# A change to a kernel

A Trainium2 kernel in Tile for eight cores. Each change is traced through the code before it is run; then its result is given, and at the end why.

## The inputs

From the reference program:

~~~python
kernel_name = 'mk_prb_d1_jaxref_r8_d83dfd'
_drawn_inputs = setup_float32
def setup_float32(seed: int=0):
    np.random.seed(seed)
    _w = jnp.asarray
    def _L0_attn_setup():
        import jax, jax.numpy as jnp
        import numpy as np
        H = 32
        G = 8
        D = 128
        HID = 512
        THETA = 10000.0
        def _rope(x, pos):
            half = D // 2
            inv_freq = 1.0 / THETA ** (jnp.arange(0, half, dtype=jnp.float32) / half)
            ang = pos[:, None].astype(jnp.float32) * inv_freq[None, :]
            cos = jnp.cos(ang)[None, None]
            sin = jnp.sin(ang)[None, None]
            x1, x2 = (x[..., :half], x[..., half:])
            return jnp.concatenate([x1 * cos - x2 * sin, x1 * sin + x2 * cos], axis=-1)
        key = jax.random.key(0)
        ks = jax.random.split(key, 9)
        s = 0.02
        return {'hidden_states': jax.random.normal(ks[0], (1, 256, HID), jnp.float32), 'Wq': jax.random.normal(ks[1], (HID, H * D), jnp.float32) * s, 'bq': jnp.zeros((H * D,), jnp.float32), 'Wk': jax.random.normal(ks[2], (HID, G * D), jnp.float32) * s, 'bk': jnp.zeros((G * D,), jnp.float32), 'Wv': jax.random.normal(ks[3], (HID, G * D), jnp.float32) * s, 'bv': jnp.zeros((G * D,), jnp.float32), 'Wo': jax.random.normal(ks[4], (H * D, HID), jnp.float32) * s, 'bo': jnp.zeros((HID,), jnp.float32)}
    _L0_attn_in = _L0_attn_setup()
    def _L0_ffn_setup():
        import jax, jax.numpy as jnp
        import numpy as np
        ALPHA = 32
        R = 16
        SCALING = ALPHA / R
        key = jax.random.key(0)
        k1, k2, k3, k4 = jax.random.split(key, 4)
        B_, S, D = (4, 256, 512)
        H, r, O = (8, R, 512)
        x = jax.random.normal(k1, (B_, S, D), dtype=jnp.float32)
        A = jax.random.normal(k2, (H, r, D), dtype=jnp.float32) * 0.02
        Bm = jax.random.normal(k3, (H, O, r), dtype=jnp.float32) * 0.02
        Wr = jax.random.normal(k4, (H, D), dtype=jnp.float32) * 0.02
        br = jnp.zeros((H,), dtype=jnp.float32)
        return {'x': x, 'A': A, 'B': Bm, 'Wr': Wr, 'br': br}
    _L0_ffn_in = _L0_ffn_setup()
    _d = {'L0_attn_hidden_states': _L0_attn_in['hidden_states'], 'L0_attn_Wq': _L0_attn_in['Wq'], 'L0_attn_bq': _L0_attn_in['bq'], 'L0_attn_Wk': _L0_attn_in['Wk'], 'L0_attn_bk': _L0_attn_in['bk'], 'L0_attn_Wv': _L0_attn_in['Wv'], 'L0_attn_bv': _L0_attn_in['bv'], 'L0_attn_Wo': _L0_attn_in['Wo'], 'L0_attn_bo': _L0_attn_in['bo'], 'L0_ffn_A': _L0_ffn_in['A'], 'L0_ffn_B': _L0_ffn_in['B'], 'L0_ffn_Wr': _L0_ffn_in['Wr'], 'L0_ffn_br': _L0_ffn_in['br']}
    _x0 = _d['L0_attn_hidden_states']
    _d['L0_attn_hidden_states'] = jax.random.normal(jax.random.fold_in(jax.random.key(0), 1), (1, 1024, 512), dtype=_x0.dtype)
    del _x0
    return _d
def setup_float32(seed=0):
    import zlib
    import numpy as np
    out = dict(_drawn_inputs(seed))
    spreads = {'L0_attn_bq': (0.0, 0.8),
     'L0_attn_bk': (0.0, 0.8),
     'L0_attn_bv': (0.0, 0.1),
     'L0_attn_bo': (0.0, 0.1),
     'L0_ffn_br': (0.0, 0.1)}
    factors = {'L0_attn_Wq': 6.127, 'L0_attn_Wk': 5.973}
    for name, (base, spread) in spreads.items():
        noise = np.random.default_rng([zlib.crc32(name.encode()), seed]).standard_normal(out[name].shape)
        drawn = base * np.exp(spread * noise) if base else spread * noise
        out[name] = jnp.asarray(drawn.astype(out[name].dtype))
    for name, factor in factors.items():
        out[name] = (out[name] * factor).astype(out[name].dtype)
    return out
def setup_inputs():
    return {k: jnp.asarray(v).astype(jnp.bfloat16) for k, v in setup_float32(0).items()}
~~~

## The kernel

This version passes the check below.

~~~python
import numpy as np
import ml_dtypes
from concourse import mybir, bass
F32 = mybir.dt.float32
BF = mybir.dt.bfloat16
ACT = mybir.ActivationFunctionType
ALU = mybir.AluOpType
AX = mybir.AxisListType
ALL = ("core_a", "core_b", "hbm")
GROUPS = [list(range(8))]
S = 1024
HID = 512
D = 128
H = 4
KT = HID // 128
NT = S // 128
CW = HID // 8
EPS = 1e-5
SAFE_LO = 1e-30
SAFE_HI = 1e30
MASKED = -3.0e38
BLOCK = (2, 3)
def input_shard_spec():
    return {
        "L0_attn_Wq": (None, ALL),
        "L0_attn_bq": (ALL,),
        "L0_attn_Wk": (None, ALL),
        "L0_attn_bk": (ALL,),
        "L0_attn_Wv": (None, ALL),
        "L0_attn_bv": (ALL,),
        "L0_attn_Wo": (ALL, None),
        "L0_attn_bo": (ALL,),
        "L0_ffn_B": (None, ALL, None),
    }
def _tables():
    half = D // 2
    inv = (1.0 / 10000.0 ** (np.arange(half, dtype=np.float32) / half)).astype(np.float32)
    ang = inv[:, None] * np.arange(S, dtype=np.float32)[None, :]
    c, s = np.cos(ang), np.sin(ang)
    cos = np.concatenate([c, c], 0)
    sin = np.concatenate([s, -s], 0)
    return cos.astype(ml_dtypes.bfloat16), sin.astype(ml_dtypes.bfloat16)
def _consts():
    ident = np.eye(128, dtype=np.float32)
    return ident.astype(ml_dtypes.bfloat16)
def kernel(tc, ins, outs):
    nc = tc.nc
    x = ins["L0_attn_hidden_states"]
    out = outs[0]
    cos_np, sin_np = _tables()
    cos_d = nc.inline_tensor(cos_np, name="rope_cos")
    sin_d = nc.inline_tensor(sin_np, name="rope_sin")
    const_d = nc.inline_tensor(_consts(), name="pe_consts")
    pid = nc.sync.partition_id()
    with (
        tc.sbuf_pool(name="w", bufs=1) as wp,
        tc.sbuf_pool(name="st", bufs=2) as sp,
        tc.sbuf_pool(name="pp", bufs=24) as pp,
        tc.tile_pool(name="dp", bufs=2, space=bass.MemoryType.DRAM) as dp,
        tc.psum_pool(name="ps", bufs=3) as ps,
        tc.psum_pool(name="pm", bufs=3) as pm,
        tc.psum_pool(name="pc", bufs=1) as pc,
    ):
        warm = wp.tile([128, HID], BF, name="warm")
        nc.gpsimd.memset(warm[:], 0.0)
        epsc = wp.tile([128, 1], F32, name="epsc")
        nc.gpsimd.memset(epsc[:], EPS)
        wact = wp.tile([128, 1], F32, name="wact")
        nc.scalar.activation(wact[:], epsc[:], ACT.Abs_reciprocal_sqrt)
        v1 = wp.tile([128, NT, D + 1], BF, name="v1")
        nc.gpsimd.memset(v1[:, :, D:D + 1], 1.0)
        wps = ps.tile([128, HID], F32, name="wps", tag="s")
        def keep_warm(n):
            for _ in range(n):
                nc.tensor.matmul(wps[:], lhsT=warm[:, 0:128], rhs=warm[:], start=True, stop=True)
        cst = wp.tile([128, 128], BF, name="cst")
        ident = cst[:, 0:128]
        wk = wp.tile([128, KT, D], BF, name="wk")
        wv = wp.tile([128, KT, D], BF, name="wv")
        wq = wp.tile([128, KT, H * D], BF, name="wq")
        wo = wp.tile([128, H, HID], BF, name="wo")
        cos = wp.tile([128, S], BF, name="cos")
        sin = wp.tile([128, S], BF, name="sin")
        braw = wp.tile([8, D], BF, name="braw")
        xp = [wp.tile([128, 2, HID], BF, name=f"x{c}") for c in range(2)]
        xu = wp.tile([64, HID], BF, name="xu")
        xv2 = x[0].rearrange("(c t p) f -> c p t f", t=2, p=128)
        wqv = ins["L0_attn_Wq"][:, :].rearrange("(k p) n -> p k n", p=128)
        xo = wp.tile([128, NT, CW], BF, name="xo")
        a_raw = wp.tile([128, HID], BF, name="a_raw")
        wr_raw = wp.tile([8, HID], BF, name="wr_raw")
        b_raw = wp.tile([CW, 8, 16], BF, name="b_raw")
        bob = wp.tile([128, CW], BF, name="bob")
        brb = wp.tile([128, 8], BF, name="brb")
        def early_loads():
            nc.sync.dma_start(out=xp[0][:, 0], in_=xv2[0, :, 0])
            nc.scalar.dma_start(out=cst[:], in_=const_d[:, :])
            nc.sync.dma_start(out=xp[0][:, 1], in_=xv2[0, :, 1])
            nc.scalar.dma_start(out=wk[:], in_=ins["L0_attn_Wk"][:, :].rearrange("(k p) n -> p k n", p=128))
            nc.sync.dma_start(out=xp[1][:], in_=xv2[1])
            nc.sync.dma_start(out=wq[:, :, 0:256], in_=wqv[:, :, 0:256])
            nc.sync.dma_start(out=wq[:, :, 256:512], in_=wqv[:, :, 256:512])
            nc.gpsimd.dma_start(out=braw[4:5, :], in_=ins["L0_attn_bk"][:].rearrange("(h d) -> h d", d=D))
            nc.gpsimd.dma_start(out=braw[0:4, :], in_=ins["L0_attn_bq"][:].rearrange("(h d) -> h d", d=D))
            nc.gpsimd.dma_start(out=bvb[:], in_=ins["L0_attn_bv"][:].partition_broadcast(128))
            nc.gpsimd.dma_start(out=a_raw[:], in_=ins["L0_ffn_A"][:, :, :].rearrange("h r d -> (h r) d"))
            nc.sync.dma_start(out=xu[:], in_=x[0, bass.ds(pid * 64 + 512, 64), :])
            nc.sync.dma_start(out=wv[:], in_=ins["L0_attn_Wv"][:, :].rearrange("(k p) n -> p k n", p=128))
            nc.sync.dma_start(out=cos[:], in_=cos_d[:, :])
            nc.sync.dma_start(out=sin[:], in_=sin_d[:, :])
        def late_loads():
            nc.sync.dma_start(out=wo[:], in_=ins["L0_attn_Wo"][:, :].rearrange("(h p) n -> p h n", p=128))
            nc.sync.dma_start(out=wr_raw[:], in_=ins["L0_ffn_Wr"][:, :])
            nc.sync.dma_start(out=b_raw[:], in_=ins["L0_ffn_B"][:, :, :].rearrange("h o r -> o h r"))
            nc.sync.dma_start(out=xo[:], in_=x[0].rearrange("(i p) f -> p i f", p=128)[:, :, bass.ds(pid * CW, CW)])
            nc.sync.dma_start(out=bob[:], in_=ins["L0_attn_bo"][:].partition_broadcast(128))
            nc.sync.dma_start(out=brb[:], in_=ins["L0_ffn_br"][:].partition_broadcast(128))
        bcol = wp.tile([128, 8], F32, name="bcol")
        bvb = wp.tile([128, D], BF, name="bvb")
        def bias_columns():
            bt = pm.tile([128, 8], BF, name="bt", tag="m")
            nc.tensor.transpose(bt[:, 0:5], braw[0:5, :], ident[0:5, 0:5])
            nc.scalar.activation(bcol[:, 0:5], bt[:, 0:5], ACT.Copy)
        xns = {}
        xt = lambda t: xu[:] if t == "u" else xp[t // 2][:, t % 2, :]
        rows = lambda t: slice(0, 64) if t == "u" else slice(0, 128)
        xnTa = wp.tile([128, KT, S], BF, name="xnT")
        xnT = [xnTa[:, :, c * 256:c * 256 + 256] for c in range(4)]
        qkT = [wp.tile([128, H + 1, 256], BF, name=f"qkT{c}") for c in range(4)]
        lns = {}
        def bn(t):
            st = sp.tile([128, 6], F32, name="bst", tag="bst", bufs=5)
            nc.vector.bn_stats(st[rows(t)], xt(t))
            lns[t] = [st]
        def aggr(t):
            mv = sp.tile([128, 2], F32, name="mv", tag="mv", bufs=5)
            nc.vector.bn_aggr(mv[rows(t)], lns[t][0][rows(t)])
            rs = sp.tile([128, 1], F32, name="rs", tag="rs", bufs=5)
            nc.scalar.activation(rs[rows(t)], mv[rows(t), 1:2], ACT.Abs_reciprocal_sqrt, bias=epsc[rows(t)])
            lns[t] += [mv, rs]
        def norm(t):
            st, mv, rs = lns[t]
            xn = sp.tile([128, HID], BF, name="xn", tag="xn", bufs=5)
            nc.vector.tensor_scalar(xn[rows(t)], xt(t), mv[rows(t), 0:1], rs[rows(t)], op0=ALU.subtract, op1=ALU.mult)
            xns[t] = xn
        xuT = wp.tile([128, KT, 64], BF, name="xuT")
        def flip_upper():
            tp = pm.tile([128, KT, 64], BF, name="tu", tag="m")
            for k in range(KT):
                nc.tensor.transpose(tp[:, k, :], xns["u"][0:64, k * 128:(k + 1) * 128], ident[0:64, 0:64])
            nc.vector.tensor_copy(xuT[:], tp[:])
        def transpose_to(dst, xn, act=False, bank=None):
            if bank is None:
                tp = pm.tile([128, KT, 128], BF, name="tp", tag="m")
            else:
                tp = pc.tile([128, 2 * KT, 128], BF, name=f"tq{bank}", tag=f"c{bank}")[:, 0:KT]
            for k in range(KT):
                nc.tensor.transpose(tp[:, k, :], xn[:, k * 128:(k + 1) * 128], ident)
            if act:
                nc.scalar.activation(dst, tp[:], ACT.Copy)
            else:
                nc.vector.tensor_copy(dst, tp[:])
        def flip(t, xn, act):
            transpose_to(xnT[t // 2][:, :, (t % 2) * 128:(t % 2) * 128 + 128], xn, act, t % 2)
        groups = ((4, 0), (1, 2), (3,))
        rope_in = {}
        proj = {}
        def project_mm(c, gi, cols=slice(0, 256)):
            if c not in proj:
                proj[c] = [None] * 3, sp.tile([128, H + 1, 256], BF, name="qb", tag="qb", bufs=4)
            qs, qb = proj[c]
            if qs[gi] is None:
                if c == 3 and gi < 2:
                    qs[gi] = pc.tile([128, 2, 256], F32, name="q", tag=f"c{gi}")
                else:
                    qs[gi] = ps.tile([128, 2, 256], F32, name="q", tag="s")
            for n, u in enumerate(groups[gi]):
                w = wk if u == 4 else wq[:, :, u * D:(u + 1) * D]
                for k in range(KT):
                    nc.tensor.matmul(qs[gi][:, n, cols], lhsT=w[:, k, :], rhs=xnT[c][:, k, cols], start=k == 0, stop=k == KT - 1)
        def project_out_sb(c, gi):
            qs, qb = proj[c]
            for n, u in enumerate(groups[gi]):
                if c == 3 and gi > 0:
                    nc.vector.tensor_scalar(qb[:, u, :], qs[gi][:, n, :], bcol[:, u:u + 1], None, op0=ALU.add)
                else:
                    nc.scalar.activation(qb[:, u, :], qs[gi][:, n, :], ACT.Identity, bias=bcol[:, u:u + 1])
        def project_swap(c):
            qb = proj[c][1]
            sw = sp.tile([128, H + 1, 256], BF, name="sw", tag="sw", bufs=3)
            nc.sync.dma_start(out=sw[0:64], in_=qb[64:128])
            nc.sync.dma_start(out=sw[64:128], in_=qb[0:64])
            rope_in[c] = qb, sw
        def project(c, mid=None):
            for gi in range(3):
                project_mm(c, gi)
                project_out_sb(c, gi)
                if gi == 1 and mid:
                    mid()
            project_swap(c)
        def value_steps(c):
            vp = pm.tile([128, 2, D], F32, name="vp", tag="m")
            for a in range(2):
                for k in range(KT):
                    nc.tensor.matmul(vp[:, a], lhsT=xnT[c][:, k, a * 128:(a + 1) * 128], rhs=wv[:, k, :], start=k == 0, stop=k == KT - 1)
                if a == 0:
                    yield
            nc.vector.tensor_tensor(v1[:, 2 * c:2 * c + 2, 0:D], vp[:], bvb[:].unsqueeze(1).to_broadcast([128, 2, D]), op=ALU.add)
        def value(c):
            for _ in value_steps(c):
                pass
        ropes = {}
        def rope_cos(c, eng):
            qb = proj[c][1]
            ra = sp.tile([128, H + 1, 256], BF, name="ra", tag="ra")
            eng.tensor_tensor(ra[:], qb[:], table(cos, c), op=ALU.mult)
            ropes[c] = ra
        rope_out = {}
        def rope_rb(c):
            rope_out[c] = sp.tile([128, H + 1, 256], BF, name="rb", tag="rb")
            nc.vector.tensor_tensor(rope_out[c][:], rope_in[c][1][:], table(sin, c), op=ALU.mult)
        def rope_add(c):
            nc.vector.tensor_tensor(qkT[c][:], ropes[c][:], rope_out[c][:], op=ALU.subtract)
        def rope_sin(c):
            rope_rb(c)
            rope_add(c)
        def table(t, c):
            return t[:, c * 256:c * 256 + 256].unsqueeze(1).to_broadcast([128, H + 1, 256])
        scale = 1.0 / float(np.sqrt(D))
        probs = {}
        rall = wp.tile([128, NT, 2, 2], F32, name="rall")
        def score(i, j):
            s = ps.tile([128, 512], F32, name="s", tag="s")
            nc.tensor.matmul(s[:], lhsT=qkT[j // 2][:, 4, (j % 2) * 128:(j % 2) * 128 + 128], rhs=qkT[i // 2][:, 0:4, (i % 2) * 128:(i % 2) * 128 + 128], start=True, stop=True)
            p = pp.tile([128, H, 128], BF, name="p", tag="p")
            nc.scalar.activation(p[:].rearrange("p h q -> p (h q)"), s[:], ACT.Exp, scale=scale)
            if j == i:
                nc.gpsimd.affine_select(out=p[:], in_=p[:], pattern=[[0, H], [1, 128]], base=0, channel_multiplier=-1, compare_op=ALU.is_ge, fill=0.0)
            probs[i, j] = p
        ctx = {}
        def pv(i, h, j):
            if h == 0 and j == 0:
                ctx[i] = [pc.tile([128, 2, 256], F32, name=f"c{b}", tag=f"c{b}")[:, :, 0:D + 1] for b in range(2)]
            if i == NT - 1 and h == 3 and j == 0:
                ctx["h3"] = ps.tile([128, 2, 256], F32, name="c3", tag="s")[:, 0, 0:D + 1]
            dst = ctx["h3"] if i == NT - 1 and h == 3 else ctx[i][h // 2][:, h % 2, :]
            nc.tensor.matmul(dst, lhsT=probs[i, j][:, h, :], rhs=v1[:, j, :], start=j == 0, stop=j == i)
        ctn = {}
        ctT = {}
        def block_transpose(i):
            tr = sp.tile([128, 4, 32, H], BF, name="tr", tag="tr")
            nc.vector.transpose(tr[:].rearrange("p g c h -> p g h c"), ctn[i][:])
            ct = sp.tile([128, 4, 32 * H], BF, name="ctb", tag="ctb", bufs=3)
            scratch = dp.tile([4, 4, 32, 32 * H], BF, name="scratch", tag="scratch")
            nc.sync.dma_start(out=scratch[:].rearrange("g a r f -> (a r) g f"), in_=tr[:].rearrange("p g c h -> p g (c h)"))
            for g in range(4):
                nc.sync.dma_start(out=ct[32 * g:32 * g + 32], in_=scratch[g].rearrange("a r f -> r a f"))
            ctT[i] = ct[:].rearrange("p a (c h) -> p (a c) h", h=H)
        def normalise(i, b):
            c = ctx[i][b]
            r = rall[:, i, b]
            nc.vector.reciprocal(r, c[:, :, D])
            if i in BLOCK:
                if b == 0:
                    ctn[i] = sp.tile([128, 4, H, 32], BF, name="cnb", tag="cnb")
                nc.vector.tensor_tensor(
                    ctn[i][:, :, 2 * b:2 * b + 2, :].rearrange("p g h c -> p h g c"),
                    c[:, :, 0:D].rearrange("p h (g c) -> p h g c", g=4),
                    r.unsqueeze(2).unsqueeze(3).to_broadcast([128, 2, 4, 32]),
                    op=ALU.mult,
                )
                if b == 1:
                    block_transpose(i)
                return
            cn = sp.tile([128, 2, D], BF, name="cn", tag=f"cn{b}")
            nc.vector.tensor_tensor(cn[:], c[:, :, 0:D], r.unsqueeze(2).to_broadcast([128, 2, D]), op=ALU.mult)
            ctn[i, b] = cn
        def normalise_head(n):
            c = ctx[NT - 1][1][:, 0, :] if n == 0 else ctx["h3"]
            r = rall[:, NT - 1, 1, n:n + 1]
            nc.vector.reciprocal(r, c[:, D:D + 1])
            cn = sp.tile([128, D], BF, name="cnh", tag=f"cnh{n}")
            nc.vector.tensor_scalar(cn[:], c[:, 0:D], r, None, op0=ALU.mult)
            ctn["h", n] = cn
        def flip_head(n):
            tp = pm.tile([128, D], BF, name="ctp", tag="m")
            nc.tensor.transpose(tp[:], ctn["h", n][:], ident)
            ct = sp.tile([128, D], BF, name="cth", tag=f"cth{n}")
            nc.vector.tensor_copy(ct[:], tp[:])
            ctT["h", n] = ct
        def flip_ctx(i, b):
            tp = pm.tile([128, 2, D], BF, name="ctp", tag="m")
            for n in range(2):
                nc.tensor.transpose(tp[:, n, :], ctn[i, b][:, n, :], ident)
            ct = sp.tile([128, 2, D], BF, name="ct", tag=f"ct{b}")
            nc.vector.tensor_copy(ct[:], tp[:])
            ctT[i, b] = ct
        ops = {}
        def project_out(i, b):
            if b == 0:
                ops[i] = pm.tile([128, HID], F32, name="op", tag="m")
            for n in range(2):
                lhsT = ctT[i][:, :, 2 * b + n] if i in BLOCK else ctT[i, b][:, n, :]
                nc.tensor.matmul(ops[i][:], lhsT=lhsT, rhs=wo[:, 2 * b + n, :], start=b == 0 and n == 0, stop=b == 1 and n == 1)
            if b == 1:
                part = sp.tile([128, HID], BF, name="part", tag="part", bufs=3)
                nc.scalar.activation(part[:], ops[i][:], ACT.Copy)
                send(i, part)
        xoT = wp.tile([128, KT, 128], BF, name="xoT")
        def ffn_rows():
            nc.sync.dma_start(out=xoT[:], in_=xnTa[:, :, bass.ds(pid * 128, 128)])
        xb = wp.tile([128, NT, CW], F32, name="xb")
        def ffn_a():
            nc.gpsimd.tensor_tensor(xb[:], xo[:], bob[:].unsqueeze(1).to_broadcast([128, NT, CW]), op=ALU.add)
            wt = pm.tile([128, KT, 8], BF, name="wt", tag="m")
            for k in range(KT):
                nc.tensor.transpose(wt[:, k, :], wr_raw[:, k * 128:(k + 1) * 128], ident[0:8, 0:8])
            wrT = wp.tile([128, KT, 8], BF, name="wrT")
            nc.vector.tensor_copy(wrT[:], wt[:])
            return wrT
        aT = wp.tile([128, KT, 128], BF, name="aT")
        def ffn_at():
            tp = pm.tile([128, KT, 128], BF, name="ta", tag="m")
            for k in range(KT):
                nc.tensor.transpose(tp[:, k, :], a_raw[:, k * 128:(k + 1) * 128], ident)
            return (tp,)
        def ffn_at_out(tp):
            nc.scalar.activation(aT[:], tp[:], ACT.Copy)
        def ffn_b():
            bt2 = pm.tile([128, CW], BF, name="bt2", tag="m")
            nc.tensor.transpose(bt2[:], b_raw[:].rearrange("p h r -> p (h r)"), ident[0:CW, 0:CW])
            bT = wp.tile([128, CW], BF, name="bT")
            nc.scalar.activation(bT[:], bt2[:], ACT.Copy)
            return bT
        def ffn_c(wrT):
            lo = pm.tile([128, 256], F32, name="lo", tag="m")
            for k in range(KT):
                nc.tensor.matmul(lo[:, 128:136], lhsT=xoT[:, k, :], rhs=wrT[:, k, :], start=k == 0, stop=k == KT - 1)
            for k in range(KT):
                nc.tensor.matmul(lo[:, 0:128], lhsT=xoT[:, k, :], rhs=aT[:, k, :], start=k == 0, stop=k == KT - 1)
            low = sp.tile([128, 136], F32, name="low", tag="low")
            nc.vector.tensor_copy(low[:], lo[:, 0:136])
            lg = sp.tile([128, 8], F32, name="lg", tag="lg")
            nc.vector.tensor_tensor(lg[:], low[:, 128:136], brb[:], op=ALU.add)
            mx = sp.tile([128, 1], F32, name="mx", tag="mx")
            nc.vector.tensor_reduce(mx[:], lg[:], AX.X, ALU.max, negate=True)
            ex = sp.tile([128, 8], F32, name="ex", tag="ex")
            sm = sp.tile([128, 1], F32, name="sm", tag="sm")
            nc.scalar.activation(ex[:], lg[:], ACT.Exp, bias=mx[:], accum_out=sm[:])
            return low, ex, sm
        def ffn_d(low, ex, sm):
            rc = sp.tile([128, 1], F32, name="rc", tag="rc")
            nc.vector.reciprocal(rc[:], sm[:])
            sc = sp.tile([128, 8], F32, name="sc", tag="sc")
            nc.vector.tensor_scalar(sc[:], ex[:], rc[:], 16.0, op0=ALU.mult, op1=ALU.mult)
            ls = sp.tile([128, 8, 16], BF, name="ls", tag="ls")
            nc.vector.tensor_tensor(ls[:], low[:, 0:128].rearrange("p (h r) -> p h r", h=8), sc[:].unsqueeze(2).to_broadcast([128, 8, 16]), op=ALU.mult)
            return ls
        recv = wp.tile([128, NT, 9, CW], BF, name="recv")
        spans = [(0, 3), (4, 5), (6, 6), (7, 7)]
        ow = [wp.tile([128, b - a + 1, CW], BF, name=f"o{n}") for n, (a, b) in enumerate(spans)]
        evs = [wp.tile([128, b - a + 1, 8, CW], BF, name=f"ev{n}") for n, (a, b) in enumerate(spans)]
        lsA = wp.tile([128, 8, 128], BF, name="lsA")
        votes = wp.tile([1, 8, NT * H], F32, name="votes")
        ones = wp.tile([128, 1], BF, name="ones")
        nc.gpsimd.memset(ones[:], 1.0)
        ov = out[0].rearrange("(i p) f -> p i f", p=128)
        with tc.collective(replica_groups=GROUPS, shared_outs=[recv[:, i, 0:8, :] for i in range(NT)] + [t[:] for t in evs + [lsA, votes]] + [xnTa[:, :, 512:1024]], sems=15) as cc:
            def exchange(src, dst, sem):
                inc = cc.remote_dma_broadcast_einops(dst, src, remote_sem=sem, rearrange="R p (S f) -> S p R f")
                cc.wait_inc(sem, inc, acquire=[dst])
            def send(i, part):
                exchange(part[:], recv[:, i, 0:8, :], cc.sems[i])
            def reduce(*tiles):
                for i in tiles:
                    n = next(n for n, (a, b) in enumerate(spans) if a <= i <= b)
                    with nc.allow_low_precision(reason="nine addends summed in float32, rounded once"):
                        nc.vector.tensor_reduce(ow[n][:, i - spans[n][0], :], recv[:, i].rearrange("p r f -> p f r"), AX.X, ALU.add)
            def allgather(src, dst, sem, pattern):
                inc = cc.remote_dma_broadcast_einops(dst[:], src, remote_sem=sem, repeat=pattern)
                cc.wait_inc(sem, inc, acquire=[dst[:]])
            def gather(n):
                allgather(ow[n][:], evs[n], cc.sems[9 + n], "R p i f -> S p i R f")
            def store(n):
                a, b = spans[n]
                nc.sync.dma_start(out=ov[:, a:b + 1, :], in_=evs[n][:].rearrange("p i r f -> p i (r f)"))
            def ffn_e(ls):
                lt = pm.tile([128, 128], BF, name="lt", tag="m")
                nc.tensor.transpose(lt[:], ls[:].rearrange("p h r -> p (h r)"), ident)
                lsT = wp.tile([128, 128], BF, name="lsT")
                nc.vector.tensor_copy(lsT[:], lt[:])
                allgather(lsT[:], lsA, cc.sems[8], "R p f -> S p R f")
            def ffn_f(bT):
                acc = pm.tile([128, NT, CW], F32, name="acc", tag="m")
                for i in range(NT):
                    nc.tensor.matmul(acc[:, i, :], lhsT=lsA[:, i, :], rhs=bT[:], start=True, stop=True)
                nc.vector.tensor_tensor(recv[:, :, 8, :], acc[:], xb[:], op=ALU.add)
            ffn = []
            hcol = [slice(0, 320), slice(320, 512)]
            extra = {}
            def attend(i):
                nxt = [(i + 2, i + 2)] + [(i + 2, j) for j in range(i + 2)] if i + 2 < NT else []
                pvs = [(h, j) for h in range(H) for j in range(i + 1)]
                half = len(pvs) // 2
                every = len(pvs) / max(len(nxt), 1) if i > 1 else 1
                done = 0
                for n, (h, j) in enumerate(pvs):
                    while done < len(nxt) and n >= done * every:
                        score(*nxt[done])
                        done += 1
                    pv(i, h, j)
                    if n == half - 1:
                        normalise(i, 0)
                    if i < NT - 1 and n == len(pvs) - 1:
                        normalise(i, 1)
                    if i == NT - 1:
                        if n == 23:
                            normalise_head(0)
                        if n == 31:
                            normalise_head(1)
                        if n == 26:
                            flip_ctx(i, 0)
                        if n == 31:
                            flip_head(0)
                    if i - 1 not in BLOCK:
                        if n == (half // 2 if i < 6 else half // 2 + 3):
                            flip_ctx(i - 1, 0)
                            flip_ctx(i - 1, 1)
                        if n == (half + half // 2 if i < NT - 1 else 23):
                            project_out(i - 1, 0)
                            project_out(i - 1, 1)
                    if i - 2 in BLOCK and n == half + half // 2:
                        project_out(i - 2, 0)
                        project_out(i - 2, 1)
                    for f in extra.get((i, n * 8 // len(pvs)), ()) if n == 0 or n * 8 // len(pvs) != (n - 1) * 8 // len(pvs) else ():
                        f()
            with tc.manual_schedule():
                early_loads()
                keep_warm(5)
                bn(0)
                aggr(0)
                norm(0)
                bn(1)
                aggr(1)
                flip(0, xns[0], False)
                project_mm(0, 0, slice(0, 128))
                norm(1)
                flip(1, xns[1], True)
                for gi in range(1, 3):
                    project_mm(0, gi, slice(0, 128))
                bn(2)
                bn(3)
                aggr(2)
                aggr(3)
                norm(2)
                norm(3)
                bn("u")
                project_mm(0, 0, slice(128, 256))
                bias_columns()
                fa = ffn_at()
                project_out_sb(0, 0)
                flip(2, xns[2], False)
                aggr("u")
                project_mm(0, 1, slice(128, 256))
                project_out_sb(0, 1)
                flip(3, xns[3], False)
                norm("u")
                project_mm(0, 2, slice(128, 256))
                project_out_sb(0, 2)
                project_swap(0)
                value(0)
                ffn_at_out(*fa)
                project_mm(1, 0, slice(0, 128))
                flip_upper()
                project_mm(1, 0, slice(128, 256))
                project_out_sb(1, 0)
                allgather(xuT[:], xnTa[:, :, 512:1024].rearrange("p k (r c) -> p k r c", r=8), cc.sems[14], "R p k c -> S p k R c")
                rope_cos(0, nc.gpsimd)
                project_mm(1, 1)
                project_out_sb(1, 1)
                project_mm(1, 2)
                project_out_sb(1, 2)
                project_swap(1)
                value(1)
                nc.scalar.activation(wact[:], epsc[:], ACT.Exp)
                late_loads()
                project_mm(2, 0)
                project_out_sb(2, 0)
                project_mm(2, 1)
                project_out_sb(2, 1)
                rope_sin(0)
                project_mm(2, 2)
                project_out_sb(2, 2)
                project_swap(2)
                rope_cos(1, nc.gpsimd)
                rope_cos(2, nc.gpsimd)
                value(2)
                rope_sin(1)
                project_mm(3, 0)
                project_out_sb(3, 0)
                score(0, 0)
                score(1, 1)
                score(1, 0)
                project_mm(3, 1)
                project_out_sb(3, 1)
                project_mm(3, 2)
                project_out_sb(3, 2)
                project_swap(3)
                ffn_rows()
                value(3)
                rope_rb(2)
                score(2, 2)
                score(2, 0)
                score(2, 1)
                for h in range(H):
                    pv(0, h, 0)
                    if h % 2:
                        normalise(0, h // 2)
                ffn.append(ffn_a())
                rope_add(2)
                extra[1, 2] = [lambda: rope_cos(3, nc.gpsimd)]
                extra[2, 2] = [lambda: ffn.append(ffn_b())]
                extra[2, 4] = [lambda: ffn.append(ffn_c(ffn[0]))]
                extra[2, 7] = [lambda: ffn.append(ffn_d(*ffn[2]))]
                extra[3, 1] = [lambda: rope_rb(3)]
                extra[3, 4] = [lambda: ffn_e(ffn[3])]
                extra[3, 6] = [lambda: rope_add(3)]
                extra[4, 5] = [lambda: ffn_f(ffn[1])]
                extra[5, 1] = [lambda: reduce(0, 1)]
                extra[5, 4] = [lambda: reduce(2)]
                extra[6, 1] = [lambda: reduce(3), lambda: gather(0), lambda: store(0)]
                extra[6, 6] = [lambda: reduce(4)]
                extra[7, 3] = [lambda: reduce(5), lambda: gather(1), lambda: store(1)]
                for i in range(1, 6):
                    attend(i)
                attend(6)
                attend(7)
                oph = [ps.tile([128, w], F32, name="oph", tag="s") for w in (320, 192)]
                cth = [ctT[7, 0][:, 0, :], ctT[7, 0][:, 1, :], ctT["h", 0][:]]
                for h in range(3):
                    if h == 2:
                        flip_head(1)
                    for n in range(2):
                        nc.tensor.matmul(oph[n][:], lhsT=cth[h], rhs=wo[:, h, hcol[n]], start=h == 0, stop=False)
                for n in range(2):
                    nc.tensor.matmul(oph[n][:], lhsT=ctT["h", 1][:], rhs=wo[:, 3, hcol[n]], start=False, stop=True)
                part7 = sp.tile([128, HID], BF, name="part7", tag="part7")
                nc.scalar.activation(part7[:, hcol[0]], oph[0][:], ACT.Copy)
                nc.vector.tensor_copy(part7[:, hcol[1]], oph[1][:])
                send(7, part7)
                reduce(6)
                inside = wp.tile([128, NT * H], F32, name="inside")
                rflat = rall[:].rearrange("p i b h -> p (i b h)")
                nc.vector.tensor_scalar(inside[:], rflat, SAFE_HI, None, op0=ALU.is_le)
                good = wp.tile([128, NT * H], BF, name="good")
                nc.vector.scalar_tensor_tensor(good[:], rflat, SAFE_LO, inside[:], op0=ALU.is_ge, op1=ALU.mult)
                total = pm.tile([1, NT * H], F32, name="total", tag="m")
                nc.tensor.matmul(total[:], lhsT=ones[:], rhs=good[:], start=True, stop=True)
                mine = wp.tile([1, NT * H], F32, name="mine")
                nc.scalar.activation(mine[:], total[:], ACT.Copy)
                allgather(mine[:], votes, cc.sems[13], "R p f -> S p R f")
                gather(2)
                reduce(7)
                gather(3)
                store(2)
                store(3)
                vsum = wp.tile([1, 1], F32, name="vsum")
                nc.vector.tensor_reduce(vsum[:], votes[:].rearrange("p r f -> p (r f)"), AX.X, ALU.add)
                bad = wp.tile([1, 1], mybir.dt.int32, name="bad")
                nc.vector.tensor_scalar(bad[:], vsum[:], 8.0 * 128 * NT * H - 0.5, None, op0=ALU.is_lt)
                flag = nc.values_load(bad[0:1, 0:1], min_val=0, max_val=1)
        with tc.If(flag != 0, preferred_fallthrough_block=False):
            partf = wp.tile([128, NT, HID], BF, name="partf")
            for i in range(NT):
                n = (i + 1) * 128
                opf = pc.tile([128, HID], F32, name="opf", tag="c1")
                for h in range(H):
                    sc = sp.tile([128, S], F32, name="sc_f", tag="sc_f")
                    for k0 in range(0, n, 256):
                        w = min(256, n - k0)
                        sf = ps.tile([128, 256], F32, name="sf", tag="s")
                        nc.tensor.matmul(sf[:, 0:w], lhsT=qkT[i // 2][:, h, (i % 2) * 128:(i % 2) * 128 + 128], rhs=qkT[k0 // 256][:, 4, 0:w], start=True, stop=True)
                        nc.scalar.activation(sc[:, k0:k0 + w], sf[:, 0:w], ACT.Copy)
                    nc.gpsimd.affine_select(out=sc[:, n - 128:n], in_=sc[:, n - 128:n], pattern=[[-1, 128]], base=0, channel_multiplier=1, compare_op=ALU.is_ge, fill=MASKED)
                    mxf = sp.tile([128, 1], F32, name="mxf", tag="mxf")
                    nc.vector.tensor_reduce(mxf[:], sc[:, 0:n], AX.X, ALU.max)
                    nc.vector.tensor_scalar(sc[:, 0:n], sc[:, 0:n], mxf[:], None, op0=ALU.subtract)
                    pf = sp.tile([128, S], BF, name="pf", tag="pf")
                    smf = sp.tile([128, 1], F32, name="smf", tag="smf")
                    nc.scalar.activation(pf[:, 0:n], sc[:, 0:n], ACT.Exp, scale=scale, accum_out=smf[:])
                    rcf = sp.tile([128, 1], F32, name="rcf", tag="rcf")
                    nc.vector.reciprocal(rcf[:], smf[:])
                    nc.vector.tensor_scalar(pf[:, 0:n], pf[:, 0:n], rcf[:], None, op0=ALU.mult)
                    cf = pc.tile([128, 128], F32, name="cf", tag="c0")
                    for j in range(i + 1):
                        tf = pm.tile([128, 128], BF, name="tf", tag="m")
                        nc.tensor.transpose(tf[:], pf[:, j * 128:j * 128 + 128], ident)
                        pt = sp.tile([128, 128], BF, name="pt", tag="pt")
                        nc.vector.tensor_copy(pt[:], tf[:])
                        nc.tensor.matmul(cf[:], lhsT=v1[:, j, 0:D], rhs=pt[:], start=j == 0, stop=j == i)
                    ctf = sp.tile([128, 128], BF, name="ctf", tag="ctf")
                    nc.vector.tensor_copy(ctf[:], cf[:])
                    nc.tensor.matmul(opf[:], lhsT=ctf[:], rhs=wo[:, h, :], start=h == 0, stop=h == H - 1)
                nc.scalar.activation(partf[:, i, :], opf[:], ACT.Copy)
            recvf = wp.tile([128, NT, 8, CW], BF, name="recvf")
            evf = wp.tile([128, NT, 8, CW], BF, name="evf")
            with tc.collective(replica_groups=GROUPS, shared_outs=[recvf[:], evf[:]], sems=2) as cf2:
                inc = cf2.remote_dma_broadcast_einops(recvf[:], partf[:], remote_sem=cf2.sems[0], rearrange="R p i (S f) -> S p i R f")
                cf2.wait_inc(cf2.sems[0], inc, acquire=[recvf[:]])
                nc.vector.tensor_copy(recv[:, :, 0:8, :], recvf[:])
                of = wp.tile([128, NT, CW], BF, name="of")
                for i in range(NT):
                    with nc.allow_low_precision(reason="nine addends summed in float32, rounded once"):
                        nc.vector.tensor_reduce(of[:, i, :], recv[:, i].rearrange("p r f -> p f r"), AX.X, ALU.add)
                inc = cf2.remote_dma_broadcast_einops(evf[:], of[:], remote_sem=cf2.sems[1], repeat="R p i f -> S p i R f")
                cf2.wait_inc(cf2.sems[1], inc, acquire=[evf[:]])
                nc.sync.dma_start(out=ov[:, :, :], in_=evf[:].rearrange("p i r f -> p i (r f)"))
~~~

## The check

Each version is built for the chip and then run in the instruction-level simulator with its race detector on. The run must end, and the outputs must be finite and agree with the reference within bounds. A version can fail by a data race, a semaphore race, a deadlock, NaN or inf, wrong values, a read of memory that it has not written, or a refusal by the build. The simulator fills memory that was never written with NaN and refuses most reads of bytes that still belong to an earlier tile. Tile gives a tile its slot at its first write; tiles of one tag take their slots in the order in which the code first writes them, while other ready work may be reordered; a deadlock over slots is found when the kernel is built.

## Change 1, to the kernel above

~~~diff
--- before.py
+++ after.py
@@ -426,9 +426,12 @@
                         if n == (half // 2 if i < 6 else half // 2 + 3):
                             flip_ctx(i - 1, 0)
                             flip_ctx(i - 1, 1)
-                        if n == (half + half // 2 if i < NT - 1 else 23):
+                        if i != 2 and n == (half + half // 2 if i < NT - 1 else 23):
                             project_out(i - 1, 0)
                             project_out(i - 1, 1)
+                    if i == 3 and n == half:
+                        project_out(1, 0)
+                        project_out(1, 1)
                     if i - 2 in BLOCK and n == half + half // 2:
                         project_out(i - 2, 0)
                         project_out(i - 2, 1)
@@ -523,7 +526,7 @@
                 extra[2, 4] = [lambda: ffn.append(ffn_c(ffn[0]))]
                 extra[2, 7] = [lambda: ffn.append(ffn_d(*ffn[2]))]
                 extra[3, 1] = [lambda: rope_rb(3)]
-                extra[3, 4] = [lambda: ffn_e(ffn[3])]
+                extra[3, 5] = [lambda: ffn_e(ffn[3])]
                 extra[3, 6] = [lambda: rope_add(3)]
                 extra[4, 5] = [lambda: ffn_f(ffn[1])]
                 extra[5, 1] = [lambda: reduce(0, 1)]
~~~

### Trace

1. The hunks.
   - Hunk 1a: `if i != 2 and n == ...` removes `project_out(1, 0)` and `project_out(1, 1)` from `attend(2)`. It touches `ops[1]` (PSUM pool `pm`, tag "m", 3 slots), `part` (3 slots) and `send(1)` with `cc.sems[1]`.
   - Hunk 1b: `if i == 3 and n == half:` adds the same two calls in `attend(3)`.
   - Hunk 2: `ffn_e(ffn[3])` moves from `extra[3, 4]` to `extra[3, 5]`. It touches `lt` (tag "m"), `lsT`, `lsA` and `cc.sems[8]`.

2. Is tile 1 projected exactly once?
   - i=1 projects tile 0 at n=6 (8 pvs, half 4), since i != 2.
   - i=2 has 12 pvs and half 6. Its old point was n=9, which is now skipped.
   - i=3 has 16 pvs and half 8. The new `if` stands at the level of `if i - 1 not in BLOCK`, not inside it, so 2 being in BLOCK does not hide it. It fires once, at n=8.
   - i=4 and i=5 project 2 and 3 through `i - 2 in BLOCK`. i=5, 6 and 7 project 4, 5 and 6 through the old branch, where i != 2 holds.
   - Every tile is sent once, tile 7 by `send(7, part7)`.

3. Does `ffn_e` still run?
   - The bucket is n*8//16. At n=9 it is 4 and at n=10 it is 5, so the change-of-bucket test holds and `ffn_e` runs once, at n=10.
   - `ffn[3]` was appended by `extra[2, 7]`: 12 pvs, n=11 gives 88//12=7 and n=10 gives 6. The list order is ffn_a, ffn_b, ffn_c, ffn_d, so index 3 is `ls`.
   - The reader `ffn_f` is at `extra[4, 5]`: 20 pvs, n=13. That follows `attend(3)` and the `wait_inc` with `acquire=[dst[:]]`.

4. Are the operands of the late projection still alive?
   - `ctT[1, b]` is written by `flip_ctx(1, b)` in `attend(2)` at n=3. Tags `ct0` and `ct1` have 2 slots each.
   - Writers of `ct0` in order are tile 0 (`attend(1)`), tile 1, then tile 4 (`attend(5)`); 2 and 3 go through `ctb`. Tile 4 takes tile 0's slot, whose last reader is in `attend(1)`.
   - Tile 1's slot is next written by tile 5 in `attend(6)`, long after the new read. No stale read arises.

5. Could the "m" ring deadlock?
   - First writes now run: `ctp`, `ctp`, `bt2` (n=3 of i=2), `lo` (n=6), `op`1 (i=3, n=8), `lt` (n=10), `acc` (i=4, n=13), `op`2 (i=4, n=15).
   - `op`1 needs one of the three slots free, at the latest that of the second `ctp`. Its only reader is `nc.vector.tensor_copy(ct[:], tp[:])` in `attend(2)`.
   - `lt` needs one too, at the latest that of `bt2`, read by the `bT` ACT copy in `attend(2)`. `acc` needs one, at the latest that of `lo`, read by the `low` copy.
   - `op`2 needs one, at the latest that of `op`1, read by the `part` copy emitted in the same `project_out(1, 1)` call.
   - Each release is emitted earlier than the write that needs it, so no cycle forms.

6. Does the new position create a wait between engines?
   - At i=3, n=8, PE has issued four of the six scores of row 5. The `part` copy goes on ACT after their exps and depends only on `op`1.
   - Those exps depend on earlier matmuls, and `score(5, j)` reads `qkT[2]`, complete since `rope_add(2)`. `rope_add(3)` at n=12 is needed first by row 6 in `attend(4)`.
   - `part` order is 0, 1, 2 in three slots, so the third write needs no release. Nothing points forward.

7. Are PSUM accumulation and banks sound?
   - `op` is [128, 512] F32, one whole 2 KiB bank. Four matmuls run with start only at b=0, n=0 and stop at b=1, n=1, adjacent as before.
   - The Trainium skill's PSUM page says a `first_mm` matmul clears bits over its bank and quadrants. The open `pv` group lies in a `pc` bank, so it keeps its bits.
   - ACT reads `op` after the last matmul by Tile's tracked dependency.

8. Can a semaphore be met by the wrong increment?
   - `send(1)` keeps `cc.sems[1]` and `ffn_e` keeps `cc.sems[8]`, each with one exchange.
   - The relative order is unchanged: send(0), send(1), the `lsA` gather, send(2). All eight cores run the same code, so peers agree.
   - The lowering of the remote broadcast is not printed; nothing in the printed lines makes the later issue differ.

9. Does anything read `recv[:, 1]` too early? `reduce(0, 1)` is at `extra[5, 1]`, two rows after the send and its acquire. `recv[:, :, 8, :]` is written by `ffn_f` in `attend(4)`, also before it.

10. Shapes, dtypes and sizes are unchanged, so there is no new legality or space question. The riskiest access is the late read of `ctT[1, b]`, closed by the two-slot `ct` tags whose next writer is tile 4, in tile 0's slot. The forecast is that the version passes, with the same values computed slightly later.

Verdict before the run: it passes the check (chance of passing: 95 in 100).

### Result

The version passed the check.

## Why change 1 passed

A near version read memory that it had not written, or went out of bounds:

~~~text
concourse.bass_interp.WorkerFailure: Worker process crashed during simulation: 1 (exit code 1), 2 (exit code 1), 3 (exit code 1), 4 (exit code 1), 5 (exit code 1), 6 (exit code 1), 7 (exit code 1), 8 (exit code 1)
Worker 1 raised RuntimeError: Attempt to read data for sbuf tensor lsA_163 (id: 48) accessed memory that's uninitialized
(The other workers' errors are in this exception's `raised`, and on stderr.)
~~~

From that version to this one:

~~~diff
--- before.py
+++ after.py
@@ -527,5 +527,5 @@
                 extra[2, 7] = [lambda: ffn.append(ffn_d(*ffn[2]))]
                 extra[3, 1] = [lambda: rope_rb(3)]
-                extra[3, 6] = [lambda: ffn_e(ffn[3])]
+                extra[3, 5] = [lambda: ffn_e(ffn[3])]
                 extra[3, 6] = [lambda: rope_add(3)]
                 extra[4, 5] = [lambda: ffn_f(ffn[1])]
~~~

The change could most easily have broken at the key under which `ffn_e` is stored. `extra` is a plain dict read by `extra.get((i, n * 8 // len(pvs)), ())`, so a second assignment to a key replaces the first list.

The near version wrote `extra[3, 6] = [lambda: ffn_e(ffn[3])]` directly above `extra[3, 6] = [lambda: rope_add(3)]`. The second line discards the first, so `ffn_e` and its `allgather(lsT[:], lsA, cc.sems[8], "R p f -> S p R f")` are never traced. That is the only writer of `lsA`, and `ffn_f` reads it with `lhsT=lsA[:, i, :]`. This fits the message, which names `lsA_163` as uninitialized; the reader is likely that matmul.

The deciding rule is Python's dict assignment, visible in the code. Here `extra[3, 5]` is assigned nowhere else. With 16 pvs in `attend(3)` bucket 5 is first met at n=10, after `ffn_d` at n=11 of `attend(2)` and before `ffn_f` at n=13 of `attend(4)`.

The moved projection also holds. `ctT[1, b]` keeps its slot until tile 5's flip in `attend(6)`, and `send(1)` comes well before `reduce(0, 1)` in `attend(5)`.

On a chip. No chip run of this version is shown, and a pass in the simulator leaves that open.

The trace in hindsight. The forecast was right. Step 3 decided it: `ffn_e` runs once, at n=10, after `ls` exists and before `ffn_f`. It recounted the bucket but did not test whether another line assigns key (3, 5); none does, so its finding holds, yet the near version's fault was not looked for. Steps 4 and 5 close the late projection: tile 5 is the next writer of tile 1's slot, and the third tag "m" predecessor is released earlier each time. Step 8 rested on the unprinted lowering of the remote broadcast; the result settles that doubt for the simulator only.

To carry over. When a callback is moved to another key of a schedule dict, check that no other line assigns that key and that the key's bucket is reached between the callback's producer and its reader; a duplicate key silently drops the earlier callback and leaves its output unwritten.
